# A change to a kernel

A Trainium2 kernel in raw Bass. Each change is traced through the code before it is run; then its result is given, and at the end why.

## The inputs

From the reference program:

~~~python
kernel_name = 'mk_lm_tower_d1_tok_ids1024_r4_34e422'
~~~

The reference program's inputs, by name, type and shape:

~~~text
x: int32 [16, 128]
L0_tok_level_emb: float32 [32, 256]
L0_attn_Wq: float32 [256, 256]
L0_attn_bq: float32 [256]
L0_attn_Wk: float32 [256, 64]
L0_attn_bk: float32 [64]
L0_attn_Wv: float32 [256, 64]
L0_attn_bv: float32 [64]
L0_attn_Wo: float32 [256, 256]
L0_attn_bo: float32 [256]
L0_ffn_W1: float32 [1024, 256]
L0_ffn_b1: float32 [1024]
L0_ffn_W2: float32 [256, 1024]
L0_ffn_b2: float32 [256]
~~~

## The kernel

This version passes the check below. Parts that the changes do not touch are left out, as marked.

~~~python
from contextlib import ExitStack
import concourse.bass as bass
from concourse import mybir
F32 = mybir.dt.float32
F32R = mybir.dt.float32r
BF16 = mybir.dt.bfloat16
I32 = mybir.dt.int32
ALU = mybir.AluOpType
ACT = mybir.ActivationFunctionType
AX_X = mybir.AxisListType.X
P = 128
OPEN_TOKENS = (40, 91, 123)
# ... lines 13 to 15 left out
ABSENT = -1e30
def level_tower(nc, x, emb, Wq, bq, Wk, bk, Wv, bv, Wo, bo, W1, b1, W2, b2, out):
    B, S = x.shape
    L, D = emb.shape
    KVD = Wk.shape[1]
    HD = 16
    KV = KVD // HD
    G = D // HD // KV
    F = W1.shape[0]
    KC = D // P
    FC = F // P
    BG = P // L
    NG = B // BG
    HALF = NG // 2
    H2 = G // 2
    GB = BG * KV
    RH = HALF * P
    VW = KVD + KV
    SCALE = float(HD) ** -0.5
    assert S == P and L == 32 and D == 2 * P and G == 4 and KV == 4 and NG == 4 and F % P == 0
    ctx = ExitStack()
    with ctx:
        def sb(name, shape, dt=F32):
            return ctx.enter_context(nc.sbuf_tensor(name, shape, dt))
        def sem(name):
            return ctx.enter_context(nc.semaphore(name))
        pswt = [ctx.enter_context(nc.psum_tensor(f"pswt{i}", [P, 512], F32)) for i in range(2)]
        psmisc = [ctx.enter_context(nc.psum_tensor(f"psmisc{i}", [P, 512], F32)) for i in range(2)]
        psg = [ctx.enter_context(nc.psum_tensor(f"psg{i}", [P, 512], F32)) for i in range(NG)]
        tok3 = sb("tok3", [3 * B, S], I32)
        emb1 = sb("emb1", [L, D])
        emb4 = sb("emb4", [P, D])
        wq = sb("wq", [P, KC, D])
# ... lines 49 to 58 stand in the diff
        b2_bc = sb("b2_bc", [P, D])
        b1c = sb("b1c", [P, FC])
        w1 = sb("w1", [P, FC, D])
# ... lines 62 to 73 stand in the diff
        pidx = sb("pidx", [P, 1], I32)
        pint = sb("pint", [P, 4], I32)
        pnum = sb("pnum", [P, 4])
        pm64 = sb("pm64", [P, 1])
        lowrow = sb("lowrow", [P, 1])
        ridx = sb("ridx", [P, P], I32)
        jdx = sb("jdx", [P, GB], I32)
        jlev = sb("jlev", [P, P], I32)
        jseq = sb("jseq", [B, P], I32)
        opc = sb("opc", [3 * B, 2])
# ... lines 84 to 88 left out
        opened = sb("opened", [3 * B, S])
        drop = sb("drop", [3 * B, 2 * S], BF16)
        clip = sb("clip", [B, 2 * S])
        lev = sb("lev", [B, 2 * S], BF16)
        ends = sb("ends", [B, 4])
        endx = sb("endx", [B, 2, P], BF16)
        oh = sb("oh", [P, NG, S], F32R)
# ... lines 96 to 102 stand in the diff
        rs1 = sb("rs1", [L, 1])
        xn1 = sb("xn1", [L, D])
        xT1 = sb("xT1", [P, KC, L])
        xT4 = sb("xT4", [P, KC, BG, L])
        qs = sb("qs", [P, P], F32R)
        ktm = sb("ktm", [P, P])
        khi = sb("khi", [P, P], F32R)
        klo = sb("klo", [P, P], F32R)
        vo = sb("vo", [P, VW])
        voc = sb("voc", [P, B, VW])
# ... lines 113 to 118 left out
        et = sb("et", [P, NG, BG, P])
        rec = sb("rec", [P, NG, GB])
        cn = sb("cn", [P, NG, BG * KVD])
# ... lines 122 to 129 stand in the diff
        rs2 = sb("rs2", [P, NG])
        xn2 = sb("xn2", [P, NG, D])
        xhi = sb("xhi", [P, KC, NG, P], F32R)
        xlo = sb("xlo", [P, KC, NG, P], F32R)
# ... lines 134 to 137 left out
        sg = sb("sg", [P, 2, 2048], BF16)
        tern = sb("tern", [P, 2, 2048], BF16)
        w1T = sb("w1T", [P, FC, KC, P], F32R)
        w2T = sb("w2T", [P, FC, D], F32R)
        NHR = 4
        NH = 2 * FC
# ... lines 144 to 152 stand in the diff
        d_w1 = [sem(f"d_w1_{i}") for i in range(2)]
        d_w2 = [sem(f"d_w2_{i}") for i in range(2)]
        d_wo = [sem(f"d_wo_{i}") for i in range(4)]
        d_out = sem("d_out")
        c_ones = sem("c_ones")
        c_iota = sem("c_iota")
        c_misc = sem("c_misc")
        c_pnum = sem("c_pnum")
        c_ident = sem("c_ident")
# ... lines 162 to 167 stand in the diff
        c_rep = sem("c_rep")
        c_clip = sem("c_clip")
# ... lines 170 to 173 left out
        v_zero = sem("v_zero")
# ... lines 175 to 180 left out
        v_ends = sem("v_ends")
# ... lines 182 to 188 left out
        p_cnt = sem("p_cnt")
        v_cpos = sem("v_cpos")
# ... lines 191 to 195 left out
        p_xT1 = sem("p_xT1")
        a_xT1 = sem("a_xT1")
# ... lines 198 to 204 stand in the diff
        v_ktm = sem("v_ktm")
        v_khi = sem("v_khi")
# ... lines 207 to 219 left out
        p_et = sem("p_et")
        a_exp = sem("a_exp")
        p_ctx = sem("p_ctx")
        v_rec = sem("v_rec")
# ... lines 224 to 235 stand in the diff
        g_rs2 = sem("g_rs2")
        v_xn2 = sem("v_xn2")
        p_xT2 = sem("p_xT2")
        a_xhi = sem("a_xhi")
# ... lines 240 to 246 stand in the diff
        v_tern = sem("v_tern")
        p_wt = sem("p_wt")
        a_wt = sem("a_wt")
        p_f1 = sem("p_f1")
        a_hr = sem("a_hr")
        a_hh = sem("a_hh")
# ... lines 253 to 261 stand in the diff
        ROUND_ON_VECTOR = (0, 1, 2, 5, 6, 8, 11, 12, 14)
        def rounded_by_act(n):
# ... lines 264 to 267 left out
        w1_rows = W1.rearrange("(p j) d -> p j d", j=FC)
        w2_rows = W2.rearrange("(c p) f -> p c f", p=P)
        wo_rows = Wo.rearrange("(k a e d) n -> a e k d n", k=KV, a=2, e=H2)
        def halves(w, i):
# ... lines 272 to 288 stand in the diff
                c = slice(i * FC // 2, (i + 1) * FC // 2)
                sp.dma_start(w1[:, c, :], w1_rows[:, c, :]).then_inc(d_w1[i], 16)
            for i in range(2):
                sp.dma_start(w2[:, i, :], w2_rows[:, i, :]).then_inc(d_w2[i], 16)
            for a in range(2):
                for e in range(H2):
                    sp.dma_start(wo[64 * a:64 * a + 64, e, :], wo_rows[a, e]).then_inc(d_wo[2 * a + e], 16)
            sp.dma_start(emb4[:], emb.unsqueeze(0).to_broadcast([BG, L, D])).then_inc(d_emb4, 16)
            sp.dma_start(bo_bc[:], bo.unsqueeze(0).to_broadcast([P, D])).then_inc(d_bo, 16)
            sp.dma_start(b1c[:], b1.rearrange("(p j) -> p j", j=FC)).then_inc(d_b1, 16)
            sp.dma_start(b2_bc[:], b2.unsqueeze(0).to_broadcast([P, D])).then_inc(d_b2, 16)
            out_t = out.rearrange("b s d -> s b d")
            for g in range(NG):
                for e in range(2):
                    if e == 0:
                        sp.wait_ge(a_out, g + 1)
                    else:
                        sp.wait_ge(v_out, g + 1)
                    b0 = g * BG + 2 * e
                    sp.dma_start(out_t[:, b0:b0 + 2, :], osb[:, g, 2 * e:2 * e + 2, :]).then_inc(d_out, 16)
            sp.wait_ge(d_out, 16 * 2 * NG)
        @block.gpsimd
        def _(pool):
# ... lines 312 to 317 left out
            nc.gpsimd.memset(clip[:].rearrange("b (s e) -> b s e", e=2)[:, :, 0:1], float(1 - L)).then_inc(c_clip, 1)
            nc.gpsimd.iota(jseq[:], pattern=[[BG, NG], [0, 2], [1, BG], [0, KV]], base=0, channel_multiplier=0).then_inc(c_iota, 1)
            nc.gpsimd.iota(jlev[:], pattern=[[0, KV], [1, L]], base=0, channel_multiplier=0).then_inc(c_iota, 1)
            nc.gpsimd.memset(ones[:], 1.0).then_inc(c_ones, 1)
            nc.gpsimd.memset(ones16[:], 1.0).then_inc(c_ones, 1)
            pool.wait_ge(v_ve1, 1)
            pool.wait_ge(c_misc, 1)
            nc.gpsimd.tensor_tensor(rs1[:], ve1[:], mhalf[0:L, :], ALU.pow).then_inc(g_rs1, 1)
            pool.wait_ge(d_wq, 16)
            nc.gpsimd.tensor_copy(wqh[:, 1].rearrange("p a (e k d) -> p (a e) k d", e=2, k=KV),
                                  wq[:, 1, :].rearrange("p (k h d) -> p h k d", k=KV, h=G)).then_inc(g_wqh, 1)
            nc.gpsimd.memset(reset[:], 0.0).then_inc(c_reset, 1)
            pool.wait_ge(c_reset, 1)
            for i in range(2):
                nc.gpsimd.memset(reset[:, i].rearrange("p (k l) -> p k l", l=L)[:, :, i:i + 1], ABSENT).then_inc(c_reset, 1)
            pool.wait_ge(a_xT1, 1)
            nc.gpsimd.tensor_copy(xT4[:], xT1[:].unsqueeze(2).to_broadcast([P, KC, BG, L])).then_inc(g_xT4, 1)
            pool.wait_ge(c_pnum, 1)
            nc.gpsimd.tensor_scalar(rep[:], jlev[:], pnum[:, 0:1], None, ALU.is_equal).then_inc(c_rep, 1)
# ... lines 337 to 349 stand in the diff
                c = slice(h * HALF, (h + 1) * HALF)
                pool.wait_ge(v_ve2, (h + 1) * HALF)
# ... lines 352 to 367 stand in the diff
            act.wait_ge(v_warm, 2)
            nc.scalar.activation(tiny[0:1, 1:2], tiny[0:1, 0:1], ACT.Exp).then_inc(a_table, 1)
            def q_columns(k):
                return (wqh[:, k].rearrange("p a (e k d) -> p (a e) k d", e=2, k=KV),
                        wq[:, k, :].rearrange("p (k h d) -> p h k d", k=KV, h=G))
            act.wait_ge(d_wk, 16)
# ... lines 374 to 382 stand in the diff
                act.wait_ge(p_q, 1)
                c = slice(64 * i, 64 * i + 64)
                nc.scalar.activation(qs[c, :].rearrange("p (a e l) -> p a e l", a=2, e=2)[:, :, i, :],
                                     psg[3][c, 0:2 * L].rearrange("p (a l) -> p a l", a=2), ACT.Copy).then_inc(a_qhi, 1)
            def prefix_out():
                act.wait_ge(p_pmT, 1)
                nc.scalar.activation(pmT[:].rearrange("p v n -> p (v n)"), psmisc[0][:, 0:2 * P], ACT.Copy).then_inc(a_pmT, 1)
            def max_hi():
                act.wait_ge(p_max, 1)
                nc.scalar.activation(mhi[:], psmisc[1][:, 0:P], ACT.Copy).then_inc(a_mhi, 1)
            def magnitudes(w, i):
                act.wait_ge((d_w1, d_w2)[w][i], 16)
                nc.scalar.activation(aw[:, w, i * 1024:(i + 1) * 1024], halves(w, i), ACT.Abs,
                                     accum_out=asum[:, 2 * w + i:2 * w + i + 1]).then_inc(a_abs, 1)
            def weights_out(u):
                act.wait_ge(p_wt, u + 1)
                src = (pswt, psg)[u // 4][u % 2][:, :]
                j = 2 * (u % 4)
                if u < 4:
# ... lines 402 to 420 stand in the diff
                                     ACT.Copy).then_inc(a_xhi, 1)
            def hidden(h, j):
                n = h * FC + j
# ... lines 424 to 426 left out
                if n >= NHR:
                    act.wait_ge(v_hl, n - NHR + 1)
# ... lines 429 to 437 stand in the diff
                    ins = nc.scalar.activation(osb[:, g, b, :], out_banks(g)[b][:, 0:D], ACT.Copy)
                ins.then_inc(a_out, 1)
            query_hi(0)
            query_hi(1)
            magnitudes(0, 0)
# ... lines 443 to 466 stand in the diff
            magnitudes(1, 0)
            ctx_out(3)
# ... lines 469 to 492 left out
            hidden(1, 4)
            hidden(1, 5)
# ... lines 495 to 502 stand in the diff
        def _(dve):
            V = nc.vector
            V.memset(warm[:], 0.0).then_inc(v_warm, 1)
            V.memset(tiny[:], 0.0).then_inc(v_warm, 1)
            V.memset(opc[:, 0:1], float(OPEN_TOKENS[2])).then_inc(c_opc, 1)
            V.memset(opc[:, 1:2], float(CLOSE_TOKENS[2])).then_inc(c_opc, 1)
            V.memset(drop[:], 0.0).then_inc(v_zero, 1)
            dve.wait_ge(c_opc, 2)
            V.memset(opc[0:2 * B, 0:1], float(OPEN_TOKENS[1])).then_inc(c_opc, 1)
            V.memset(opc[0:2 * B, 1:2], float(CLOSE_TOKENS[1])).then_inc(c_opc, 1)
            dve.wait_ge(c_iota, 1)
            V.tensor_scalar(pint[:, 0:1], pidx[:], L - 1, None, ALU.bitwise_and).then_inc(c_mod, 1)
            V.tensor_scalar(pint[:, 1:2], pidx[:], 4, KV - 1, ALU.logical_shift_right, ALU.bitwise_and).then_inc(c_mod, 1)
# ... lines 516 to 518 left out
            V.memset(opc[0:B, 0:1], float(OPEN_TOKENS[0])).then_inc(c_opc, 1)
            V.memset(opc[0:B, 1:2], float(CLOSE_TOKENS[0])).then_inc(c_opc, 1)
            dve.wait_ge(c_mod, 4)
            V.tensor_copy(pnum[:], pint[:]).then_inc(c_pnum, 1)
            dve.wait_ge(c_iota, 2)
            V.tensor_scalar(identf[:], ridx[:], float(P), None, ALU.is_equal).then_inc(c_ident, 1)
# ... lines 525 to 530 stand in the diff
            V.tensor_scalar(lowrow[:], pnum[:, 0:1], GB - 0.5, -1.0, ALU.is_gt, ALU.mult).then_inc(c_row, 1)
            dve.wait_ge(d_emb, 16)
# ... lines 533 to 535 left out
            V.tensor_scalar(opened[:], tok3[:], opc[:, 0:1], None, ALU.is_equal).then_inc(v_cmp, 1)
# ... lines 537 to 539 left out
            dve.wait_ge(v_zero, 1)
            V.scalar_tensor_tensor(drop[:].rearrange("b (s e) -> b s e", e=2)[:, :, 0], tok3[:], opc[:, 1:2], opened[:],
                                   ALU.is_equal, ALU.subtract).then_inc(v_drop, 1)
            dve.wait_ge(v_mv1, 1)
            V.tensor_scalar(ve1[:], mv1[:, 1:2], EPS / EMB_SCALE ** 2, None, ALU.add).then_inc(v_ve1, 1)
            V.tensor_scalar(selb[:].rearrange("p (n l) -> p n l", l=L), jdx[0:B, :].unsqueeze(2).to_broadcast([B, GB, L]),
                            pnum[0:B, 0:1], None, ALU.is_equal).then_inc(c_selb, 1)
            dve.wait_ge(c_iota, 4)
            V.tensor_scalar(sele[:], jseq[:], pnum[0:B, 0:1], None, ALU.is_equal).then_inc(c_sele, 1)
            def norm_table():
                dve.wait_ge(g_rs1, 1)
                V.tensor_scalar(xn1[:], emb1[:], mv1[:, 0:1], rs1[:, 0:1], ALU.subtract, ALU.mult).then_inc(v_xn1, 1)
            levels = lev[:].rearrange("b (s e) -> b s e", e=2)[:, :, 1]
            def level_scan():
                dve.wait_ge(p_drop, 1)
                dve.wait_ge(c_clip, 2)
                V.tensor_tensor_scan(lev[:], pswt[1][0:B, 0:2 * S], clip[:], 0.0, ALU.subtract, ALU.max).then_inc(v_lev, 1)
            def level_ends():
                dve.wait_ge(v_lev, 1)
                V.tensor_reduce(ends[:, 0:1], levels, AX_X, ALU.max).then_inc(v_ends, 1)
                V.tensor_reduce(ends[:, 1:2], levels, AX_X, ALU.min).then_inc(v_ends, 1)
            def end_codes():
                dve.wait_ge(v_ends, 2)
                for i in range(2):
                    V.scalar_tensor_tensor(ends[:, 2 + i:3 + i], ends[:, 1:2], (64.0, -64.0)[i], ends[:, 0:1],
                                           ALU.mult, ALU.add).then_inc(v_code, 1)
            def end_columns():
                dve.wait_ge(c_sele, 1)
# ... lines 568 to 579 stand in the diff
            def key_lo():
                dve.wait_ge(v_khi, 1)
                V.tensor_tensor(klo[:], ktm[:], khi[:].bitcast(F32), ALU.subtract).then_inc(v_klo, 1)
            def query_lo(i):
                c = slice(64 * i, 64 * i + 64)
                o = slice(64 - 64 * i, P - 64 * i)
                dve.wait_ge(a_qhi, i + 1)
                V.tensor_tensor(qs[o, :].rearrange("p (a e l) -> p a e l", a=2, e=2)[:, :, i, :],
                                psg[3][c, 0:2 * L].rearrange("p (a l) -> p a l", a=2),
                                qs[c, :].bitcast(F32).rearrange("p (a e l) -> p a e l", a=2, e=2)[:, :, i, :],
                                ALU.subtract).then_inc(v_qlo, 1)
            def level_onehot(i):
                dve.wait_ge(p_lev, 1)
                V.tensor_scalar(oh[:, 2 * i:2 * i + 2, :].rearrange("p g s -> p (g s)"), pswt[0][:, 256 * i:256 * (i + 1)], pnum[:, 0:1],
                                None, ALU.is_equal).then_inc(v_oh, 1)
            def level_counts(i):
                dve.wait_ge(v_oh, i + 1)
                V.tensor_reduce(cnt[:, 2 * i:2 * i + 2], oh[:, 2 * i:2 * i + 2, :].bitcast(F32), AX_X, ALU.add).then_inc(v_cnt, 1)
            def count_blocks():
                dve.wait_ge(v_cnt, 2)
                V.tensor_tensor(cb[:], cnt[:].unsqueeze(2).to_broadcast([P, NG, BG]),
                                bm[:].unsqueeze(1).to_broadcast([P, NG, BG]), ALU.mult).then_inc(v_cb, 1)
            def top_onehot(i):
                dve.wait_ge(p_ends, 1)
                dve.wait_ge(c_row, 1)
                V.scalar_tensor_tensor(top[:, i, :].rearrange("p (n k) -> p n k", k=KV),
                                       pswt[1][:, i * P:(i + 1) * P].rearrange("p (n k) -> p n k", k=KV),
                                       pnum[:, 0:1] if i == 0 else pm64[:, 0:1], bm[:].unsqueeze(1).to_broadcast([P, P // KV, KV]),
                                       ALU.is_equal, ALU.mult).then_inc(v_top, 1)
            def prefix_max(i):
                dve.wait_ge(p_s, 1)
                dve.wait_ge(c_reset, 3)
# ... lines 612 to 621 stand in the diff
                V.tensor_tensor(vo[:, 0:KVD].rearrange("p (k d) -> p k d", k=KV),
                                pswt[0][:, 0:KVD].rearrange("p (k d) -> p k d", k=KV),
                                bm[:].unsqueeze(2).to_broadcast([P, KV, HD]), ALU.mult).then_inc(v_vo, 1)
                V.tensor_copy(vo[:, KVD:VW], bm[:]).then_inc(v_vo, 1)
            def max_parts():
# ... lines 627 to 635 stand in the diff
                                ALU.mult, ALU.add).then_inc(v_part, 1)
                dve.wait_ge(v_part, w + 1)
# ... lines 638 to 644 stand in the diff
                dve.wait_ge(p_ctx, g + 1)
                src = psg[g][:, 0:BG * VW].rearrange("p (b v) -> p b v", b=BG)
                V.reciprocal(rec[:, g, :].rearrange("p (b k) -> p b k", b=BG), src[:, :, KVD:VW]).then_inc(v_rec, 1)
            def normalise(g):
                src = psg[g][:, 0:BG * VW].rearrange("p (b v) -> p b v", b=BG)
                dve.wait_ge(v_rec, g + 1)
                V.tensor_tensor(cn[:, g, :].rearrange("p (b k d) -> p b k d", b=BG, k=KV),
# ... lines 652 to 663 stand in the diff
                V.scalar_tensor_tensor(eb[:], emb4[:], EMB_SCALE, bo_bc[:], ALU.mult, ALU.add).then_inc(v_eb, 1)
            def add_table(g):
# ... lines 666 to 668 left out
                V.tensor_tensor(hq[:, g, :], psg[g][:, 0:D], eb[:], ALU.add).then_inc(v_hq, 1)
# ... lines 670 to 675 left out
            def variance_eps(g):
                dve.wait_ge(v_mv2, g + 1)
                V.tensor_scalar(ve2[:, g:g + 1], mv2[:, g, 1:2], EPS, None, ALU.add).then_inc(v_ve2, 1)
            def norm_rows(g):
                dve.wait_ge(g_rs2, g // HALF + 1)
                V.tensor_scalar(xn2[:, g, :], hq[:, g, :], mv2[:, g, 0:1], rs2[:, g:g + 1], ALU.subtract, ALU.mult).then_inc(v_xn2, 1)
            def x_lo(g):
                dve.wait_ge(a_xhi, g + 1)
                V.tensor_tensor(xlo[:, :, g, :], psg[g][:, 0:KC * P].rearrange("p (k n) -> p k n", k=KC),
                                xhi[:, :, g, :].bitcast(F32), ALU.subtract).then_inc(v_xlo, 1)
            def hidden_lo(h, j):
                n = h * FC + j
# ... lines 688 to 690 left out
                    dve.wait_ge(v_hh, rounded_by_dve(n))
# ... lines 692 to 708 stand in the diff
                    ins = V.tensor_copy(osb[:, g, b, :], out_banks(g)[b][:, 0:D])
                ins.then_inc(v_out, 1)
# ... lines 711 to 714 left out
            end_columns()
# ... lines 716 to 721 stand in the diff
            top_onehot(0)
# ... lines 723 to 726 left out
            level_counts(0)
# ... lines 728 to 738 stand in the diff
            ternary(0, 1)
            inverse_sums(0)
            ternary(0, 2)
# ... lines 742 to 751 stand in the diff
            row_moments(0)
# ... lines 753 to 759 stand in the diff
            normalise(3)
            norm_rows(0)
# ... lines 762 to 768 stand in the diff
            variance_eps(2)
# ... lines 770 to 787 left out
            hidden_lo(0, 5)
# ... lines 789 to 798 stand in the diff
            hidden_lo(1, 5)
# ... lines 800 to 807 stand in the diff
        def _(pe):
            mm = nc.tensor.matmul
            def warm_up(n):
                for _ in range(n):
                    mm(psg[0][:, :], warm[:, 0:P], warm[:], start=True, stop=True)
            def drops():
                pe.wait_ge(v_drop, 1)
                pe.wait_ge(c_seld, 1)
                mm(pswt[1][0:B, 0:2 * S], seld[:], drop[:], start=True, stop=True).then_inc(p_drop, 1)
            def table_t():
                pe.wait_ge(v_xn1, 1)
                pe.wait_ge(c_ident, 1)
# ... lines 820 to 833 stand in the diff
                levels = lev[:].rearrange("b (s e) -> b s e", e=2)[:, :, 1]
                for g in range(NG):
                    ins = mm(pswt[0][:, g * S:(g + 1) * S], selb[:, g * P:(g + 1) * P], levels, start=True, stop=True)
                ins.then_inc(p_lev, 1)
            def keys():
# ... lines 839 to 845 stand in the diff
                pe.wait_ge(a_wqh, 1)
                pe.wait_ge(g_wqh, 1)
                for a in range(2):
                    for k in range(KC):
                        ins = mm(psg[3][:, a * L:(a + 1) * L], wqh[:, k, a, :], xT1[:, k, :], start=False, stop=(k == KC - 1),
                                 skip_group_check=True)
                ins.then_inc(p_q, 1)
            def level_ends():
                pe.wait_ge(v_endx, 2)
                pe.wait_ge(c_ones, 2)
                mm(pswt[1][:, 0:2 * P], ones16[:], endx[:].rearrange("p i n -> p (i n)"), start=True, stop=True).then_inc(p_ends, 1)
            def values():
                pe.wait_ge(v_oh, 2)
                pe.wait_ge(d_bv, 16)
                mm(pswt[0][:, 0:KVD], ones[0:1, :], bvr[:], start=True, stop=False)
                pe.wait_ge(d_wv, 16)
                pe.wait_ge(g_xT4, 1)
                for k in range(KC):
                    mm(pswt[0][:, 0:KVD], xT4[:, k].rearrange("p b l -> p (b l)"), wv[:, k, :], start=False, stop=(k == KC - 1))
            def counts():
                pe.wait_ge(v_cb, 1)
                pe.wait_ge(c_rep, 1)
                mm(pswt[0][:, KVD:KVD + B], rep[:], cb[:].rearrange("p g b -> p (g b)"), start=True, stop=True).then_inc(p_cnt, 1)
            def scores():
                pe.wait_ge(v_klo, 1)
                pe.wait_ge(v_qlo, 2)
                mm(psmisc[1][:, 0:P], qs[:], khi[:], start=True, stop=False)
                mm(psmisc[1][:, 0:P], qs[:], klo[:], start=False, stop=True).then_inc(p_s, 1)
            def prefix_t():
                for i in range(2):
                    pe.wait_ge(v_pmx, i + 1)
                    ins = nc.tensor.transpose(psmisc[0][:, i * P:(i + 1) * P], pmx[:, i, :], identf[:])
                ins.then_inc(p_pmT, 1)
            def maxima():
                pe.wait_ge(a_pmT, 1)
                pe.wait_ge(v_top, 2)
                for i in range(2):
                    ins = mm(psmisc[1][:, 0:P], top[:, i, :], pmT[:, i, :], start=(i == 0), stop=(i == 1))
                ins.then_inc(p_max, 1)
# ... lines 885 to 891 stand in the diff
                for b in range(BG):
                    for g in range(NG):
                        q = slice(L * g, L * (g + 1))
                        ins = mm(psg[g][:, b * P:(b + 1) * P], sel[q, b * P:(b + 1) * P], ms[q, :], start=False, stop=True,
                                 skip_group_check=True)
# ... lines 897 to 914 stand in the diff
                for e in range(H2):
                    ins = mm(psg[g][:, 0:D], cT[:, g, e].rearrange("p b l -> p (b l)"), wo[:, e, :], start=(e == 0), stop=(e == H2 - 1))
                ins.then_inc(p_wo, 1)
            def rows_t(g):
                pe.wait_ge(v_xn2, g + 1)
                for k in range(KC):
                    ins = nc.tensor.transpose(psg[g][:, k * P:(k + 1) * P], xn2[:, g, k * P:(k + 1) * P], identf[:])
                ins.then_inc(p_xT2, 1)
            def abs_total(w):
# ... lines 924 to 928 left out
                mm(psmisc[1][:, 500:502], ones[:], asum[:, 2 * w:2 * w + 2], start=True, stop=True).then_inc(p_gam[w], 1)
            def weights_t(u):
# ... lines 931 to 942 left out
                for jj in range(2):
                    for k in range(KC):
                        j = 2 * i + jj
                        if w == 0:
                            src = tern[:, 0, j * D + k * P:j * D + (k + 1) * P]
                        else:
                            src = tern[:, 1, k * F:(k + 1) * F].rearrange("p (f j) -> p j f", j=FC)[:, j]
                        ins = mm((pswt, psg)[w][u % 2][:, (jj * KC + k) * P:(jj * KC + k + 1) * P], src, ident2[:],
                                 start=True, stop=True)
                ins.then_inc(p_wt, 1)
            def ffn1(h, j):
                n = h * FC + j
# ... lines 955 to 958 left out
                if j == 0:
                    pe.wait_ge(v_xlo, HALF * (h + 1))
# ... lines 961 to 964 left out
                for m, part in enumerate((xhi, xlo)):
                    for k in range(KC):
# ... lines 967 to 993 stand in the diff
                if g == NG - 1 and b == 0:
                    pe.wait_ge(a_hr, NH)
                    pe.wait_ge(a_hh, rounded_by_act(NH - 1))
                elif g == NG - 1 and b == 3:
                    pe.wait_ge(a_out, g)
# ... lines 999 to 1012 stand in the diff
            queries()
# ... lines 1014 to 1072 left out
            ffn2(7, 0)
            ffn1(1, 2)
# ... lines 1075 to 1081 stand in the diff
            spread(0, 1)
            spread(0, 2)
# ... lines 1084 to 1090 left out
            spread(1, 3)
            ffn1(1, 6)
# ... lines 1093 to 1099 stand in the diff
            ffn2(1, 3)
            ffn2(5, 2)
# ... lines 1102 to 1135 left out
~~~

## The check

Each version is built for the chip and then run in the instruction-level simulator with its race detector on. The run must end, and the outputs must be finite and agree with the reference within bounds. A version can fail by a data race, a semaphore race, a deadlock, NaN or inf, wrong values, a read of memory that it has not written, or a refusal by the build. The simulator fills memory that was never written with NaN and refuses most reads of bytes that still belong to an earlier tile.

## Change 1, to the kernel above

~~~diff
--- before.py
+++ after.py
@@ -49,10 +49,9 @@
         wqh = sb("wqh", [P, KC, 2, P])
         wk1 = sb("wk1", [P, KC, KVD])
         wk = sb("wk", [P, KC, 2, KVD])
-        bkr = sb("bkr", [1, 2, KVD])
-        bqr = sb("bqr", [1, 2, P])
+        bkc = sb("bkc", [P, 1])
+        bq2 = sb("bq2", [2, P])
         wv = sb("wv", [P, KC, KVD])
-        brow = sb("brow", [1, D])
         bvr = sb("bvr", [1, KVD])
         wo = sb("wo", [P, H2, D])
         bo_bc = sb("bo_bc", [P, D])
@@ -62,12 +61,15 @@
         w2 = sb("w2", [P, KC, F])
         identf = sb("identf", [P, P])
         ident2 = sb("ident2", [P, P], BF16)
-        identr = sb("identr", [P, P], F32R)
         ones = sb("ones", [P, P])
         sel = sb("sel", [P, 512], F32R)
         selb = sb("selb", [B, 512], BF16)
         seld = sb("seld", [3 * B, B], BF16)
         sele = sb("sele", [B, P], BF16)
+        seln = sb("seln", [B, B], BF16)
+        two = sb("two", [2, 2 * L])
+        above = sb("above", [B, P])
+        gone = sb("gone", [B, P], BF16)
         ones16 = sb("ones16", [B, P], BF16)
         bm = sb("bm", [P, BG])
         km = sb("km", [P, KV])
@@ -96,7 +98,6 @@
         cnt = sb("cnt", [P, NG])
         cb = sb("cb", [P, NG, BG], BF16)
         cpos = sb("cpos", [P, B])
-        cabs = sb("cabs", [P, B])
         st1 = sb("st1", [L, 6])
         mv1 = sb("mv1", [L, 2])
         ve1 = sb("ve1", [L, 1])
@@ -122,8 +123,6 @@
         cT = sb("cT", [P, NG, H2, BG, L])
         hq = sb("hq", [P, NG, D])
         hb = sb("hb", [P, NG, D])
-        hbh = sb("hbh", [P, NG, D], F32R)
-        hbl = sb("hbl", [P, NG, D], F32R)
         st2 = sb("st2", [P, NG, 6])
         mv2 = sb("mv2", [P, NG, 2])
         ve2 = sb("ve2", [P, NG])
@@ -144,9 +143,7 @@
         hr = sb("hr", [P, NHR, RH])
         hh = sb("hh", [P, NH, RH], F32R)
         hl = sb("hl", [P, NH, RH], F32R)
-        fin = sb("fin", [P, HALF, D])
-        fhi = sb("fhi", [P, NG, D], F32R)
-        flo = sb("flo", [P, NG, D], F32R)
+        fin = sb("fin", [P, NG, D])
         osb = aw[:].rearrange("p w n -> p (w n)").rearrange("p (g b d) -> p g b d", g=NG, b=BG)
         d_tok, d_emb, d_emb4, d_wq, d_wk, d_wv, d_bq, d_bk, d_bv = (sem("d_" + n) for n in "tok emb emb4 wq wk wv bq bk bv".split())
         d_bo, d_b1, d_b2 = (sem("d_" + n) for n in "bo b1 b2".split())
@@ -162,6 +159,10 @@
         c_seld = sem("c_seld")
         c_selb = sem("c_selb")
         c_sele = sem("c_sele")
+        c_seln = sem("c_seln")
+        c_two = sem("c_two")
+        v_above = sem("v_above")
+        v_gone = sem("v_gone")
         c_sel = sem("c_sel")
         c_bm = sem("c_bm")
         c_mod = sem("c_mod")
@@ -198,7 +199,6 @@
         a_wk = sem("a_wk")
         a_wqh = sem("a_wqh")
         g_wqh = sem("g_wqh")
-        a_bqr = sem("a_bqr")
         g_xT4 = sem("g_xT4")
         p_k = sem("p_k")
         p_q = sem("p_q")
@@ -224,12 +224,9 @@
         v_cn = sem("v_cn")
         p_cT = sem("p_cT")
         a_cT = sem("a_cT")
-        v_cT = sem("v_cT")
         p_wo = sem("p_wo")
         v_hq = sem("v_hq")
         g_hb = sem("g_hb")
-        g_hbh = sem("g_hbh")
-        g_hbl = sem("g_hbl")
         v_st2 = sem("v_st2")
         v_mv2 = sem("v_mv2")
         v_ve2 = sem("v_ve2")
@@ -240,7 +237,6 @@
         v_xlo = sem("v_xlo")
         a_abs = sem("a_abs")
         v_sgn = sem("v_sgn")
-        g_sgn = sem("g_sgn")
         p_gam = [sem(f"p_gam{i}") for i in range(2)]
         v_part = sem("v_part")
         v_thr = sem("v_thr")
@@ -253,9 +249,7 @@
         v_hh = sem("v_hh")
         v_hl = sem("v_hl")
         p_acc = sem("p_acc")
-        a_fhi = sem("a_fhi")
-        v_sumf = sem("v_sumf")
-        v_flo = sem("v_flo")
+        v_fin = sem("v_fin")
         p_out = sem("p_out")
         a_out = sem("a_out")
         v_out = sem("v_out")
@@ -272,17 +266,13 @@
             return w1[:, i * FC // 2:(i + 1) * FC // 2, :].rearrange("p j d -> p (j d)") if w == 0 else w2[:, i, :]
         def out_banks(g):
             return psg if g < NG - 1 else [pswt[0], pswt[1], psmisc[0], psg[0]]
-        def ctx_halves(g, c, a):
-            src = psg[g][64 * c:64 * c + 64, 0:D].rearrange("p (b a e l) -> p a e b l", b=2, a=2, e=H2)
-            dst = cT[64 * a:64 * a + 64, g].rearrange("p e (b c) l -> p c e b l", c=2)
-            return src[:, a], dst[:, c]
         @block.sync
         def _(sp):
             sp.dma_start(emb1[:], emb).then_inc(d_emb, 16)
             sp.dma_start(wk1[:], Wk.rearrange("(c p) n -> p c n", p=P)).then_inc(d_wk, 16)
             sp.dma_start(wq[:], Wq.rearrange("(c p) n -> p c n", p=P)).then_inc(d_wq, 16)
-            sp.dma_start(bkr[:], bk.unsqueeze(0).unsqueeze(0).to_broadcast([1, 2, KVD])).then_inc(d_bk, 16)
-            sp.dma_start(brow[:], bq.unsqueeze(0)).then_inc(d_bq, 16)
+            sp.dma_start(bkc[:], bk.unsqueeze(0).unsqueeze(2).to_broadcast([2, KVD, 1])).then_inc(d_bk, 16)
+            sp.dma_start(bq2[:], bq.rearrange("(k a e d) -> a e k d", k=KV, a=2, e=2)).then_inc(d_bq, 16)
             sp.dma_start(wv[:], Wv.rearrange("(c p) n -> p c n", p=P)).then_inc(d_wv, 16)
             sp.dma_start(bvr[:], bv.unsqueeze(0)).then_inc(d_bv, 16)
             for i in range(2):
@@ -337,13 +327,11 @@
             nc.gpsimd.tensor_scalar(sel[:].rearrange("p (n l) -> p n l", l=L), jdx[:].unsqueeze(2).to_broadcast([P, GB, L]),
                                     pnum[:, 3:4], -1.0, ALU.is_equal, ALU.mult).then_inc(c_sel, 1)
             pool.wait_ge(v_vo, 2)
-            pool.wait_ge(v_cpos, 2)
+            pool.wait_ge(v_cpos, 1)
             for g in range(NG):
                 bs = slice(g * BG, (g + 1) * BG)
                 nc.gpsimd.tensor_tensor(voc[:, bs, :], vo[:].unsqueeze(1).to_broadcast([P, BG, VW]),
                                         cpos[:, bs].unsqueeze(2).to_broadcast([P, BG, VW]), ALU.mult).then_inc(g_voc, 1)
-            pool.wait_ge(d_w2[0], 16)
-            nc.gpsimd.tensor_scalar(sg[:, 1, 0:1024], halves(1, 0), 0.0, 0.5, ALU.is_ge, ALU.subtract).then_inc(g_sgn, 1)
             pool.wait_ge(d_b2, 16)
             for h in range(NG // HALF):
                 gs = range(h * HALF, (h + 1) * HALF)
@@ -352,16 +340,6 @@
                 nc.gpsimd.tensor_tensor(rs2[:, c], ve2[:, c], mhalf[:].to_broadcast([P, HALF]), ALU.pow).then_inc(g_rs2, 1)
                 for g in gs:
                     nc.gpsimd.tensor_tensor(hb[:, g, :], hq[:, g, :], b2_bc[:], ALU.add).then_inc(g_hb, 1)
-                if h == 0:
-                    pool.wait_ge(d_w2[1], 16)
-                    nc.gpsimd.tensor_scalar(sg[:, 1, 1024:2048], halves(1, 1), 0.0, 0.5, ALU.is_ge, ALU.subtract).then_inc(g_sgn, 1)
-                    continue
-                for g in gs:
-                    pool.wait_ge(g_hb, g + 1)
-                    nc.gpsimd.tensor_copy(hbh[:, g, :], hb[:, g, :]).then_inc(g_hbh, 1)
-                for g in gs:
-                    pool.wait_ge(g_hbh, g - HALF + 1)
-                    nc.gpsimd.tensor_tensor(hbl[:, g, :], hb[:, g, :], hbh[:, g, :].bitcast(F32), ALU.subtract).then_inc(g_hbl, 1)
         @block.scalar
         def _(act):
             act.dma_start(tok3[:], x.unsqueeze(0).to_broadcast([3, B, S])).then_inc(d_tok, 16)
@@ -374,9 +352,6 @@
             nc.scalar.activation(wk[:], wk1[:].unsqueeze(2).to_broadcast([P, KC, 2, KVD]), ACT.Copy).then_inc(a_wk, 1)
             act.wait_ge(d_wq, 16)
             nc.scalar.activation(*q_columns(0), ACT.Copy).then_inc(a_wqh, 1)
-            act.wait_ge(d_bq, 16)
-            nc.scalar.activation(bqr[:].rearrange("p a (e k d) -> p (a e) k d", e=2, k=KV), brow[:].rearrange("p (k h d) -> p h k d", k=KV, h=G),
-                                 ACT.Copy).then_inc(a_bqr, 1)
             act.wait_ge(p_xT1, 1)
             nc.scalar.activation(xT1[:].rearrange("p k l -> p (k l)"), psmisc[0][:, 0:KC * L], ACT.Copy).then_inc(a_xT1, 1)
             def query_hi(i):
@@ -402,19 +377,12 @@
                     nc.scalar.activation(w1T[:, j:j + 2, :, :].rearrange("p j k f -> p (j k f)"), src, ACT.Copy).then_inc(a_wt, 1)
                 else:
                     nc.scalar.activation(w2T[:, j:j + 2, :].rearrange("p j d -> p (j d)"), src, ACT.Copy).then_inc(a_wt, 1)
-            def exps(g, b):
-                if g == 0 and b == 0:
-                    act.wait_ge(p_et, 1)
-                    act.wait_ge(v_cpos, 1)
-                n = g * BG + b
-                nc.scalar.activation(et[:, g, b, :], psg[g][:, b * P:(b + 1) * P], ACT.Exp,
-                                     bias=cabs[:, n:n + 1]).then_inc(a_exp, 1)
+            def exps(g):
+                act.wait_ge(p_et, 1)
+                nc.scalar.activation(et[:, g].rearrange("p b n -> p (b n)"), psg[g][:, :], ACT.Exp).then_inc(a_exp, 1)
             def ctx_out(g):
                 act.wait_ge(p_cT, g + 1)
-                for a in range(2):
-                    src, dst = ctx_halves(g, 0, a)
-                    ins = nc.scalar.activation(dst, src, ACT.Copy)
-                ins.then_inc(a_cT, 1)
+                nc.scalar.activation(cT[:, g].rearrange("p e b l -> p (e b l)"), psg[g][:, 0:D], ACT.Copy).then_inc(a_cT, 1)
             def x_hi(g):
                 act.wait_ge(p_xT2, g + 1)
                 nc.scalar.activation(xhi[:, :, g, :], psg[g][:, 0:KC * P].rearrange("p (k n) -> p k n", k=KC),
@@ -429,9 +397,6 @@
                 nc.scalar.activation(hr[:, n % NHR, :], pswt[n % 2][:, 0:RH], ACT.Relu, bias=b1c[:, j:j + 1]).then_inc(a_hr, 1)
                 if n not in ROUND_ON_VECTOR:
                     nc.scalar.activation(hh[:, n, :], pswt[n % 2][:, 0:RH], ACT.Relu, bias=b1c[:, j:j + 1]).then_inc(a_hh, 1)
-            def final_hi(g):
-                act.wait_ge(p_acc, g + 1)
-                nc.scalar.activation(fhi[:, g, :], psmisc[g % 2][:, 0:D], ACT.Copy).then_inc(a_fhi, 1)
             def result(g):
                 for b in range(2):
                     act.wait_ge(p_out, g * BG + b + 1)
@@ -443,24 +408,12 @@
             prefix_out()
             max_hi()
             magnitudes(0, 1)
-            exps(0, 0)
-            exps(0, 1)
-            exps(0, 2)
-            exps(0, 3)
-            exps(1, 0)
-            exps(1, 1)
-            exps(1, 2)
-            exps(1, 3)
-            exps(2, 0)
-            exps(2, 1)
+            exps(0)
+            exps(1)
+            exps(2)
             ctx_out(0)
-            exps(2, 2)
-            exps(2, 3)
             ctx_out(1)
-            exps(3, 0)
-            exps(3, 1)
-            exps(3, 2)
-            exps(3, 3)
+            exps(3)
             weights_out(0)
             ctx_out(2)
             weights_out(1)
@@ -495,8 +448,6 @@
             result(1)
             hidden(1, 6)
             hidden(1, 7)
-            final_hi(2)
-            final_hi(3)
             result(2)
             result(3)
         @block.vector
@@ -525,6 +476,9 @@
             dve.wait_ge(c_pnum, 1)
             dve.wait_ge(c_iota, 3)
             V.tensor_scalar(seld[:], jdx[0:3 * B, :], pnum[0:3 * B, 3:4], None, ALU.is_equal).then_inc(c_seld, 1)
+            V.tensor_scalar(two[:].rearrange("p (a l) -> p a l", a=2), jdx[0:2, 0:2].unsqueeze(2).to_broadcast([2, 2, L]),
+                            pnum[0:2, 0:1], None, ALU.is_equal).then_inc(c_two, 1)
+            V.tensor_scalar(seln[:], jdx[0:B, :], pnum[0:B, 0:1], ABSENT, ALU.is_equal, ALU.mult).then_inc(c_seln, 1)
             V.tensor_scalar(km[:], jdx[:, 0:KV], pnum[:, 1:2], SCALE, ALU.is_equal, ALU.mult).then_inc(c_bm, 1)
             V.tensor_scalar(bm[:], jdx[:, 0:KV], pnum[:, 2:3], None, ALU.is_equal).then_inc(c_bm, 1)
             V.tensor_scalar(pm64[:], pnum[:, 0:1], -64.0, None, ALU.add).then_inc(c_row, 1)
@@ -568,12 +522,19 @@
                 for i in range(2):
                     dve.wait_ge(v_code, i + 1)
                     V.tensor_scalar(endx[:, i, :], sele[:], ends[:, 2 + i:3 + i], None, ALU.mult).then_inc(v_endx, 1)
+            def gone_levels():
+                dve.wait_ge(v_ends, 2)
+                dve.wait_ge(c_iota, 5)
+                V.tensor_scalar(above[:], jlev[0:B, :], ends[:, 0:1], None, ALU.is_gt).then_inc(v_above, 1)
+                dve.wait_ge(v_above, 1)
+                V.scalar_tensor_tensor(gone[:], jlev[0:B, :], ends[:, 1:2], above[:], ALU.is_lt, ALU.add).then_inc(v_gone, 1)
             def key_blocks():
                 dve.wait_ge(c_bm, 2)
                 dve.wait_ge(p_k, 1)
-                V.tensor_tensor(ktm[:].rearrange("p (k l) -> p k l", k=KV),
-                                psmisc[1][:, 0:L].unsqueeze(1).to_broadcast([P, KV, L]),
-                                km[:].unsqueeze(2).to_broadcast([P, KV, L]), ALU.mult).then_inc(v_ktm, 1)
+                dve.wait_ge(d_bk, 16)
+                V.scalar_tensor_tensor(ktm[:].rearrange("p (k l) -> p k l", k=KV),
+                                       psmisc[1][:, 0:L].unsqueeze(1).to_broadcast([P, KV, L]), bkc[:, 0:1],
+                                       km[:].unsqueeze(2).to_broadcast([P, KV, L]), ALU.add, ALU.mult).then_inc(v_ktm, 1)
             def key_hi():
                 dve.wait_ge(v_ktm, 1)
                 V.tensor_copy(khi[:], ktm[:]).then_inc(v_khi, 1)
@@ -612,10 +573,6 @@
                 V.tensor_tensor_scan(pmx[:, i, :], reset[:, i, :], psmisc[1][:, 0:P], ABSENT, ALU.add, ALU.max).then_inc(v_pmx, 1)
             def identities():
                 V.tensor_scalar(ident2[:], ridx[:], float(P), 2.0, ALU.is_equal, ALU.mult).then_inc(c_ident, 1)
-                V.tensor_scalar(identr[:], ridx[:], float(P), None, ALU.is_equal).then_inc(c_ident, 1)
-            def absent():
-                dve.wait_ge(p_cnt, 1)
-                V.tensor_scalar(cabs[:], pswt[0][:, KVD:KVD + B], 0.5, ABSENT, ALU.is_lt, ALU.mult).then_inc(v_cpos, 1)
             def values():
                 dve.wait_ge(p_cnt, 1)
                 V.tensor_copy(cpos[:], pswt[0][:, KVD:KVD + B]).then_inc(v_cpos, 1)
@@ -627,9 +584,9 @@
                 dve.wait_ge(c_row, 2)
                 dve.wait_ge(a_mhi, 1)
                 V.scalar_tensor_tensor(ms[:], mhi[:].bitcast(F32), lowrow[:, 0:1], psmisc[1][:, 0:P], ALU.mult, ALU.add).then_inc(v_ms, 1)
-            def signs(i):
-                dve.wait_ge(d_w1[i], 16)
-                V.tensor_scalar(sg[:, 0, i * 1024:(i + 1) * 1024], halves(0, i), 0.0, 0.5, ALU.is_ge, ALU.subtract).then_inc(v_sgn, 1)
+            def signs(w, i):
+                dve.wait_ge((d_w1, d_w2)[w][i], 16)
+                V.tensor_scalar(sg[:, w, i * 1024:(i + 1) * 1024], halves(w, i), 0.0, 0.5, ALU.is_ge, ALU.subtract).then_inc(v_sgn, 1)
             def threshold(w):
                 dve.wait_ge(p_gam[w], 1)
                 V.tensor_scalar(gam[:, 2 * w:2 * w + 2], psmisc[1][:, 500:502], 0.5 / (D * F), 0.25 * EPS,
@@ -638,7 +595,7 @@
                 V.tensor_tensor(thr[:, w:w + 1], gam[:, 2 * w:2 * w + 1], gam[:, 2 * w + 1:2 * w + 2], ALU.add).then_inc(v_thr, 1)
             def ternary(w, q):
                 dve.wait_ge(v_thr, w + 1)
-                dve.wait_ge((v_sgn, g_sgn)[w], q // 2 + 1)
+                dve.wait_ge(v_sgn, 2 * w + q // 2 + 1)
                 c = slice(512 * q, 512 * q + 512)
                 V.scalar_tensor_tensor(tern[:, w, c], aw[:, w, c], thr[:, w:w + 1], sg[:, w, c], ALU.is_gt, ALU.mult).then_inc(v_tern, 1)
             def inverse_sums(g):
@@ -652,12 +609,6 @@
                                 src[:, :, 0:KVD].rearrange("p b (k d) -> p b k d", k=KV),
                                 rec[:, g, :].rearrange("p (b k) -> p b k", b=BG).unsqueeze(3).to_broadcast([P, BG, KV, HD]),
                                 ALU.mult).then_inc(v_cn, 1)
-            def ctx_out(g):
-                dve.wait_ge(p_cT, g + 1)
-                for a in range(2):
-                    src, dst = ctx_halves(g, 1, a)
-                    ins = V.tensor_copy(dst, src)
-                ins.then_inc(v_cT, 1)
             def table_bias():
                 dve.wait_ge(d_bo, 16)
                 dve.wait_ge(d_emb4, 16)
@@ -692,17 +643,10 @@
                 else:
                     dve.wait_ge(a_hh, rounded_by_act(n))
                 V.tensor_tensor(hl[:, n, :], hr[:, n % NHR, :], hh[:, n, :].bitcast(F32), ALU.subtract).then_inc(v_hl, 1)
-            def final_lo(g):
-                if g < HALF:
-                    dve.wait_ge(p_acc, g + 1)
-                    dve.wait_ge(g_hb, g + 1)
-                    for dst in (fhi, fin):
-                        V.tensor_tensor(dst[:, g, :], psmisc[g % 2][:, 0:D], hb[:, g, :], ALU.add).then_inc(v_sumf, 1)
-                    dve.wait_ge(v_sumf, 2 * (g + 1))
-                    V.tensor_tensor(flo[:, g, :], fin[:, g, :], fhi[:, g, :].bitcast(F32), ALU.subtract).then_inc(v_flo, 1)
-                else:
-                    dve.wait_ge(a_fhi, g - HALF + 1)
-                    V.tensor_tensor(flo[:, g, :], psmisc[g % 2][:, 0:D], fhi[:, g, :].bitcast(F32), ALU.subtract).then_inc(v_flo, 1)
+            def final(g):
+                dve.wait_ge(p_acc, g + 1)
+                dve.wait_ge(g_hb, g + 1)
+                V.tensor_tensor(fin[:, g, :], psmisc[g % 2][:, 0:D], hb[:, g, :], ALU.add).then_inc(v_fin, 1)
             def result(g):
                 for b in range(2, BG):
                     dve.wait_ge(p_out, g * BG + b + 1)
@@ -716,6 +660,7 @@
             key_blocks()
             key_hi()
             key_lo()
+            gone_levels()
             level_onehot(0)
             query_lo(0)
             query_lo(1)
@@ -728,11 +673,12 @@
             level_counts(1)
             count_blocks()
             identities()
-            signs(0)
-            absent()
+            signs(0, 0)
             values()
             max_parts()
-            signs(1)
+            signs(0, 1)
+            signs(1, 0)
+            signs(1, 1)
             table_bias()
             threshold(0)
             ternary(0, 0)
@@ -742,10 +688,8 @@
             normalise(0)
             inverse_sums(1)
             normalise(1)
-            ctx_out(0)
             ternary(0, 3)
             inverse_sums(2)
-            ctx_out(1)
             add_table(0)
             row_stats(0)
             normalise(2)
@@ -753,7 +697,6 @@
             variance_eps(0)
             add_table(1)
             row_stats(1)
-            ctx_out(2)
             row_moments(1)
             variance_eps(1)
             inverse_sums(3)
@@ -762,7 +705,6 @@
             norm_rows(1)
             add_table(2)
             x_lo(0)
-            ctx_out(3)
             x_lo(1)
             row_stats(2)
             row_moments(2)
@@ -789,10 +731,10 @@
             hidden_lo(0, 6)
             hidden_lo(0, 7)
             hidden_lo(1, 0)
-            final_lo(0)
+            final(0)
             hidden_lo(1, 1)
             hidden_lo(1, 2)
-            final_lo(1)
+            final(1)
             result(0)
             hidden_lo(1, 3)
             hidden_lo(1, 4)
@@ -800,8 +742,8 @@
             result(1)
             hidden_lo(1, 6)
             hidden_lo(1, 7)
-            final_lo(2)
-            final_lo(3)
+            final(2)
+            final(3)
             result(2)
             result(3)
         @block.tensor
@@ -820,14 +762,10 @@
                 for k in range(KC):
                     ins = nc.tensor.transpose(psmisc[0][:, k * L:(k + 1) * L], xn1[:, k * P:(k + 1) * P], identf[0:L, 0:L])
                 ins.then_inc(p_xT1, 1)
-            def key_bias():
-                pe.wait_ge(c_ones, 1)
-                pe.wait_ge(d_bk, 16)
-                mm(psmisc[1][:, 0:L], bkr[:].rearrange("p r n -> p (r n)"), ones[0:1, 0:L], start=True, stop=False)
             def query_bias():
-                pe.wait_ge(a_bqr, 1)
-                for a in range(2):
-                    mm(psg[3][:, a * L:(a + 1) * L], bqr[:, a], ones[0:1, 0:L], start=(a == 0), stop=False, skip_group_check=True)
+                pe.wait_ge(c_two, 1)
+                pe.wait_ge(d_bq, 16)
+                mm(psg[3][:, 0:2 * L], bq2[:], two[:], start=True, stop=False, skip_group_check=True)
             def levels_out():
                 pe.wait_ge(v_lev, 1)
                 pe.wait_ge(c_selb, 1)
@@ -839,7 +777,7 @@
                 pe.wait_ge(a_xT1, 1)
                 pe.wait_ge(a_wk, 1)
                 for k in range(KC):
-                    ins = mm(psmisc[1][:, 0:L], wk[:, k].rearrange("p r n -> p (r n)"), xT1[:, k, :], start=False, stop=(k == KC - 1))
+                    ins = mm(psmisc[1][:, 0:L], wk[:, k].rearrange("p r n -> p (r n)"), xT1[:, k, :], start=(k == 0), stop=(k == KC - 1))
                 ins.then_inc(p_k, 1)
             def queries():
                 pe.wait_ge(a_xT1, 1)
@@ -885,7 +823,11 @@
             def scores_t(g):
                 rhs = qs[:].unsqueeze(1).to_broadcast([P, BG, P])
                 mm(psg[g][:, :], khi[:], rhs, start=True, stop=False)
-                mm(psg[g][:, :], klo[:], rhs, start=False, stop=True)
+                mm(psg[g][:, :], klo[:], rhs, start=False, stop=False)
+                if g == 0:
+                    pe.wait_ge(c_seln, 1)
+                    pe.wait_ge(v_gone, 1)
+                mm(psg[g][:, :], gone[:], seln[:, g * BG:(g + 1) * BG].unsqueeze(2).to_broadcast([B, BG, P]), start=False, stop=True)
             def less_max():
                 pe.wait_ge(v_ms, 1)
                 pe.wait_ge(c_sel, 1)
@@ -897,18 +839,20 @@
                 ins.then_inc(p_et, 1)
             def context(g):
                 pe.wait_ge(g_voc, g + 1)
-                pe.wait_ge(a_exp, BG * (g + 1))
+                pe.wait_ge(a_exp, g + 1)
                 for b in range(BG):
                     ins = mm(psg[g][:, b * VW:(b + 1) * VW], et[:, g, b, :], voc[:, g * BG + b, :], start=True, stop=True)
                 ins.then_inc(p_ctx, 1)
             def context_t(g):
                 pe.wait_ge(v_cn, g + 1)
-                for b in range(2):
-                    ins = nc.tensor.transpose(psg[g][:, b * P:(b + 1) * P], cn[:, g, b * P:(b + 1) * P], identf[:])
+                dst = psg[g][:, 0:D].rearrange("p (e b l) -> p b e l", e=H2, b=BG)
+                for b in range(BG):
+                    for a in range(2):
+                        q = slice(64 * a, 64 * a + 64)
+                        ins = mm(dst[q, b], cn[q, g, b * KVD:(b + 1) * KVD], identf[q, q], start=True, stop=True)
                 ins.then_inc(p_cT, 1)
             def out_proj(g):
                 pe.wait_ge(a_cT, g + 1)
-                pe.wait_ge(v_cT, g + 1)
                 if g == 0:
                     for i in range(4):
                         pe.wait_ge(d_wo[i], 16)
@@ -967,27 +911,22 @@
                         ins = mm(pswt[n % 2][:, 0:RH], w1T[:, j, k, :], part[:, k, HALF * h:HALF * (h + 1), :].rearrange("p g n -> p (g n)"),
                                  start=(m == 0 and k == 0), stop=(m == 1 and k == KC - 1))
                 ins.then_inc(p_f1, 1)
-            def residual(g):
-                pe.wait_ge(g_hbl, g - HALF + 1)
-                if g == HALF:
-                    pe.wait_ge(c_ident, 3)
-                pe.wait_ge(v_sumf, 2 * (g - HALF + 1))
-                mm(psmisc[g % HALF][:, 0:D], identr[:], hbh[:, g, :], start=True, stop=False)
-                mm(psmisc[g % HALF][:, 0:D], identr[:], hbl[:, g, :], start=False, stop=False)
             def ffn2(j, g):
                 n = g // HALF * FC + j
                 r = g % HALF
                 pe.wait_ge(v_hl, n + 1)
+                if j == 0 and g >= HALF:
+                    pe.wait_ge(v_fin, g - HALF + 1)
                 if g < HALF and j % 2 == 0:
                     pe.wait_ge(a_wt, 5 + j // 2)
                 for m, part in enumerate((hh, hl)):
                     ins = mm(psmisc[r][:, 0:D], part[:, n, r * P:(r + 1) * P], w2T[:, j, :],
-                             start=(g < HALF and j == 0 and m == 0), stop=(j == FC - 1 and m == 1))
+                             start=(j == 0 and m == 0), stop=(j == FC - 1 and m == 1))
                 if j == FC - 1:
                     ins.then_inc(p_acc, 1)
             def spread(g, b):
                 if b == 0:
-                    pe.wait_ge(v_flo, g + 1)
+                    pe.wait_ge(v_fin, g + 1)
                 if g == 0 and b == 0:
                     pe.wait_ge(a_wt, 8)
                     pe.wait_ge(v_xlo, NG)
@@ -999,14 +938,12 @@
                 elif 1 <= g < NG - 1 and b % 2 == 0:
                     pe.wait_ge((a_out, v_out)[b // 2], g)
                 q = slice(L * b, L * (b + 1))
-                mm(out_banks(g)[b][:, 0:D], oh[q, g, :], fhi[q, g, :], start=True, stop=False)
-                mm(out_banks(g)[b][:, 0:D], oh[q, g, :], flo[q, g, :], start=False, stop=True).then_inc(p_out, 1)
+                mm(out_banks(g)[b][:, 0:D], oh[q, g, :].bitcast(F32), fin[q, g, :], start=True, stop=True).then_inc(p_out, 1)
             pe.wait_ge(v_warm, 1)
             warm_up(5)
             drops()
             warm_up(2)
             table_t()
-            key_bias()
             query_bias()
             levels_out()
             keys()
@@ -1075,7 +1012,6 @@
             ffn1(1, 3)
             ffn2(4, 1)
             ffn2(5, 1)
-            residual(2)
             ffn2(6, 1)
             ffn2(7, 1)
             spread(0, 0)
@@ -1093,7 +1029,6 @@
             ffn1(1, 7)
             ffn2(1, 2)
             ffn2(2, 2)
-            residual(3)
             ffn2(3, 2)
             ffn2(4, 2)
             ffn2(0, 3)
~~~

### Trace

1. The hunks in order.
- Buffers: `bkr`, `bqr`, `brow`, `identr`, `cabs`, `hbh`, `hbl`, `fhi`, `flo` go. `bkc`, `bq2`, `seln`, `two`, `above`, `gone` come. `fin` grows to NG rows.
- Semaphores: `c_seln`, `c_two`, `v_above`, `v_gone`, `v_fin` come. `a_bqr`, `v_cT`, `g_hbh`, `g_hbl`, `g_sgn`, `a_fhi`, `v_sumf`, `v_flo` go.
- SP: the two bias loads change shape.
- Pool: waits `v_cpos` 1, and loses the w2 signs and the split of `hb`.
- ACT: one `exps(g)` per bank, a whole `ctx_out`, no `final_hi`.
- DVE: `seln`, `two`, `gone_levels`, key bias inside `key_blocks`, all four `signs`, `final`.
- PE: new `query_bias`, `keys` starts its own group, `scores_t` gains a third matmul, `context_t` becomes eight matmuls, no `residual`, and `spread` is one fp32 matmul.

2. Key bias. `bkc` receives `[2, KVD, 1]`, 128 values, one per partition, in order r*64+n. `wk[:, k].rearrange("p r n -> p (r n)")` puts the same order on the output partitions. `keys` has `start=(k == 0)`, so trip 0 clears and trip 1 adds. The DVE operation gives (k + bk)*km. Previously the bias was in PSUM before the multiply, so the result is the same. It has one PSUM tensor, one SBUF tensor and an SBUF pointer scalar starting at partition 0. `dve.wait_ge(d_bk, 16)` closes the write before read.

3. Query bias. `two[p, a*32+l]` is 1 where a == p, from `jdx[0:2, 0:2]` against `pnum[0:2, 0:1]`, after `c_pnum` 1 and `c_iota` 3. The matmul with K=2 gives out[m, a*32+l] = bq2[a, m]. Columns m are ordered e, k, d, as `q_columns` orders `wqh`. It starts one group over 64 columns, and `queries` adds with `start=False`. Waits `c_two` 1 and `d_bq` 16 cover both operands.

4. Is the `bq2` load legal? Its source is a, e, k, d with sizes 2, 2, 4, 16 and strides 32, 16, 64, 1. The destination is [2, 128]. Unequal shapes with equal element counts already occur (`wo[64*a:..., e, :]` from a `[4, 16, 256]` view). Here e and k do not merge in the source, and a is a partition step in the destination. The last run of 16 floats is contiguous and a is dimension 0 of the SBUF side. The Trainium skill does not say how many dimensions a plain DMA may carry. This stays an open risk.

5. Removed `key_bias` also carried `c_ones` 1. `level_ends` on PE waits `c_ones` 2 before its own use of `ones16`. The printed `values` uses `ones[0:1, :]` after `v_oh` 2; the PE position of `level_ends` is left out. `v_oh` follows `level_onehot(1)`. The old `key_bias` stood before `keys`, so the question is whether `ones` is still ordered. The Pool memset of `ones` stands before `g_rs1`; ACT, PE and DVE reach `keys` through `xn1`. The Pool pow follows on the same queue. `pool.wait_ge(g_xT4)` style order is not needed if `level_ends` comes first. DVE `top_onehot(0)` waits `p_ends` 1 and precedes `level_counts(0)`. `values` shares `pswt[0]` and reaches `values` on DVE by `p_cnt`, which needs `v_cb`, so the counts come after `p_ends`. The placement of `values` itself is left out, so this is probable rather than shown.

6. The mask. The scan gives levels clipped to 0..31 and changing by at most one, so levels between the minimum and the maximum occur, and levels outside do not. `above` is l > max. `gone` is (l < min) + above, so 0 or 1. `seln[b, n]` is -1e30 where n == b. For g=0 the third matmul adds -1e30 to rows (k l) of columns 0..511 for sequences 0..3; for g=3, `seln[:, 12:16]`. Rows of `gone` use the `jlev` order k, l, the order of `ktm`. Absent levels also have count zero in `cpos`, so exp only has to be finite, and it gives 0. B is 16 and GB is 16, so `jdx[0:B, :]` fits `[B, B]`.

7. Ordering of the mask. `dve.wait_ge(v_ends, 2)`, `c_iota` 5 and `v_above` 1 cover its inputs; `jlev` is the last printed iota. PE waits `c_seln` 1 and `v_gone` 1. Could this deadlock? `gone_levels` stands after `end_columns`, whose codes already need `v_ends` 2, and Pool emits `jlev` before any wait on DVE. It closes.

8. `exps`. Each ACTIVATE reads 512 columns of one bank after `p_et` 1. `context(g)` waits `a_exp` g+1, and only then overwrites `psg[g]`. ACT runs exps 0,1,2, ctx_out 0,1, exps 3. Formerly exps(3) also followed ctx_out(1), and exps(2) is now earlier, so no new cycle forms. Dropping ACT's `v_cpos` wait goes with dropping `cabs`; Pool's count 1 is met by `values`.

9. `context_t`. For a=0,b=0: K and M are partitions and columns 0..63, and the output goes to partitions 0..63, columns e*128+l. For a=1,b=3: rows 64..127, output partitions 64..127, columns e*128+96+l. Output [64a+(k d), e, b, l] = cn[64a+32e+l, b, k, d], which is the order of `wo` and `cT`. `start=True` clears bits only, and nothing here accumulates. Could the two row tiles collide in `psg[g]`? The AWS wording is wider, but the Trainium skill's PSUM page measured the error in one bank × quadrant; here the quadrants are disjoint. `v_cn` g+1 protects the earlier contents. `ctx_out` copies all 256 columns, then `out_proj` waits `a_cT`.

10. Signs. The DVE order is (0,0), (0,1), (1,0), (1,1), giving `v_sgn` 1..4. `ternary(1, 3)` waits 2+1+1 = 4, `ternary(0, 0)` waits 1. No producer remains on Pool.

11. The tail. `final(g)` waits `p_acc` g+1 and `g_hb` g+1, then writes `fin[:, g]`. `ffn2(0, 2)` waits `v_fin` 1 before restarting `psmisc[0]`; `ffn2(0, 3)` waits 2 for `psmisc[1]`. `final(0)` and `final(1)` precede the DVE results, so no cycle is printed. Groups 2 and 3 add `hb` in `final` instead of through `residual`, once each.

12. `spread(g, 0)` waits `v_fin` g+1. Both operands are fp32 and `oh` holds 0 and 1. For g=3, b=2 uses `psmisc[0]`, whose last reader `final(2)` is covered by `v_fin` 4. `psg[0]` at b=3 still waits `a_out` 3. `identities` now ends at `c_ident` 2, and the only wait for 3 went with `residual`.

13. Weighing. No printed line breaks an order or a value. The open points are the `bq2` load, which a builder might refuse, and the order of `ones`. The riskiest new access is the mask read in `scores_t`, closed by `pe.wait_ge(v_gone, 1)`. A pass is forecast, with a build refusal as the main alternative.

Verdict before the run: it passes the check (chance of passing: 69 in 100).

### Result

The version failed with a data race.

~~~text
PsumBankConflict: PSUM bank conflict (core 0): PE WRITE(psg2) and the earlier PE WRITE(psg2) both use PSUM bank 6, partitions 0-31, and nothing orders them: the earlier instruction is PE instruction #43 and engine PE is only synchronized with PE instructions through #40. PSUM collision: two Tensor Engine matmuls from different row tiles (stationary operands at SBUF partitions 0 and 64, tiling mode 32x128) write the same PSUM bank quadrant (partitions 0-127 and 0-127) without ordering. The PE array runs different row tiles of one tiling mode concurrently; on trn2 this is NRT error 1004 (PSUM_COLLISION) at 4 or more fp32 columns per matmul and silently wrong sums at 1-2 columns.
Prior Instruction I-641 :  PE Matmult out=[dt.float32@psg2_set:[[512, 128], [1, 512]]] in=[dt.bfloat16@seln_set+8:[[16, 16], [1, 4], [0, 128]], dt.bfloat16@gone_set:[[128, 16], [1, 128]]] start_tensor_calc=False stop_tensor_calc=True tile_size=(32, 128) tile_position=(0, 0) 
Current Instruction I-649 :  PE Matmult out=[dt.float32@psg2_set:[[512, 128], [1, 128]]] in=[dt.float32r@ms_set+8192:[[128, 32], [1, 128]], dt.float32r@sel_set+32768:[[512, 32], [1, 128]]] start_tensor_calc=False stop_tensor_calc=True tile_size=(32, 128) tile_position=(64, 0) 
  Fi
~~~

## Trying a fix

The message names two PE writes into bank 6, `psg2`. The earlier, I-641 (instruction #43), is the new mask matmul of `scores_t(2)`: `gone` and `seln` have 16 partitions, so it runs as row tile 0 of mode 32x128. The later, I-649, is the first `less_max` matmul on `psg[2]`, with `sel` and `ms` at partitions 64..95, row tile 64 of that mode. PE is synchronised only through #40. Before the change only the 128-row `khi` and `klo` matmuls stood there. The last line is cut after "Fi". The repair can keep the mask out of the 32-row mode, or order the pair. Zero-padding the mask to 128 rows adds no PE wait and covers banks 1 and 3 too. In `context_t` the row tiles write disjoint quadrants.

~~~diff
--- before.py
+++ after.py
@@ -67,8 +67,8 @@
         seld = sb("seld", [3 * B, B], BF16)
         sele = sb("sele", [B, P], BF16)
-        seln = sb("seln", [B, B], BF16)
+        seln = sb("seln", [P, B], BF16)
         two = sb("two", [2, 2 * L])
         above = sb("above", [B, P])
-        gone = sb("gone", [B, P], BF16)
+        gone = sb("gone", [P, P], BF16)
         ones16 = sb("ones16", [B, P], BF16)
         bm = sb("bm", [P, BG])
@@ -479,5 +479,5 @@
             V.tensor_scalar(two[:].rearrange("p (a l) -> p a l", a=2), jdx[0:2, 0:2].unsqueeze(2).to_broadcast([2, 2, L]),
                             pnum[0:2, 0:1], None, ALU.is_equal).then_inc(c_two, 1)
-            V.tensor_scalar(seln[:], jdx[0:B, :], pnum[0:B, 0:1], ABSENT, ALU.is_equal, ALU.mult).then_inc(c_seln, 1)
+            V.tensor_scalar(seln[:], jdx[:], pnum[:, 0:1], ABSENT, ALU.is_equal, ALU.mult).then_inc(c_seln, 1)
             V.tensor_scalar(km[:], jdx[:, 0:KV], pnum[:, 1:2], SCALE, ALU.is_equal, ALU.mult).then_inc(c_bm, 1)
             V.tensor_scalar(bm[:], jdx[:, 0:KV], pnum[:, 2:3], None, ALU.is_equal).then_inc(c_bm, 1)
@@ -524,9 +524,11 @@
                     V.tensor_scalar(endx[:, i, :], sele[:], ends[:, 2 + i:3 + i], None, ALU.mult).then_inc(v_endx, 1)
             def gone_levels():
+                V.memset(gone[:], 0.0).then_inc(v_gone, 1)
                 dve.wait_ge(v_ends, 2)
                 dve.wait_ge(c_iota, 5)
                 V.tensor_scalar(above[:], jlev[0:B, :], ends[:, 0:1], None, ALU.is_gt).then_inc(v_above, 1)
                 dve.wait_ge(v_above, 1)
-                V.scalar_tensor_tensor(gone[:], jlev[0:B, :], ends[:, 1:2], above[:], ALU.is_lt, ALU.add).then_inc(v_gone, 1)
+                dve.wait_ge(v_gone, 1)
+                V.scalar_tensor_tensor(gone[0:B, :], jlev[0:B, :], ends[:, 1:2], above[:], ALU.is_lt, ALU.add).then_inc(v_gone, 1)
             def key_blocks():
                 dve.wait_ge(c_bm, 2)
@@ -827,6 +829,6 @@
                 if g == 0:
                     pe.wait_ge(c_seln, 1)
-                    pe.wait_ge(v_gone, 1)
-                mm(psg[g][:, :], gone[:], seln[:, g * BG:(g + 1) * BG].unsqueeze(2).to_broadcast([B, BG, P]), start=False, stop=True)
+                    pe.wait_ge(v_gone, 2)
+                mm(psg[g][:, :], gone[:], seln[:, g * BG:(g + 1) * BG].unsqueeze(2).to_broadcast([P, BG, P]), start=False, stop=True)
             def less_max():
                 pe.wait_ge(v_ms, 1)
~~~

The mask matmul becomes a full 128-row one, like the `klo` matmul that stood before `less_max` and passed. Rows 16..127 of `gone` are zero, so the repeated matches in `seln`, caused by `pnum[:, 0:1]` counting modulo 32, add only zeros. The memset is waited for before rows 0..15 are overwritten, and PE waits for both counts. No partition needs more space. The main risk is a later fault in the changed tail or in `context_t`, which this run never reached. Chance of passing: 79 in 100.

The patched version passed the check.

The run confirms the patched version in the simulator; it was not run on a chip. The patch cures the fault: the mask matmul now spans all 128 rows, as `klo` does, so no pair of different row tiles is left between it and `less_max`. It gives up no part of the change and costs one DVE memset of `gone` with its wait. Where the fix speaks of "banks 1 and 3", it means `psg[1]` and `psg[3]`; since `psg2` is PSUM bank 6, those are PSUM banks 5 and 7. No other printed place needs mending.

## Why change 1 failed

The deciding rule is in the message and in the Trainium skill's PSUM page: different row tiles of one tiling mode may not write one bank × quadrant at the same time, and software must order them. PE queue order alone is not enough. Before the change, `scores_t` ended on a matmul with K=128, which shares rows with every later tile. For such writes at the same time the skill measured error 1004 at four or more fp32 columns.

The trace in hindsight. The false statement is in step 13: "No printed line breaks an order or a value", with `pe.wait_ge(v_gone, 1)` as the line that closes the risk of the mask. Steps 6 and 7 checked the values of `gone` and `seln` and the waits `c_seln` and `v_gone`, and in that they hold, but they were incomplete. None of the three derived the row tile from K=16, or looked at the next writer of the bank. The printed `sb("gone", [B, P], BF16)` beside `q = slice(L * g, L * (g + 1))` in `less_max` was enough to see the pair of different row tiles. The calls of `scores_t` and `less_max` are in left-out lines; that nothing orders this pair is shown by the message. Step 9 raised the row-tile question only for `context_t`, where the output quadrants are disjoint; the patched version keeps that code.

The risks left open in steps 4 and 5, the `bq2` load and the order of `ones`, are unchanged in the patched version, which built and ran without a report. So the build did not refuse the load, and the simulator found no race on `ones`; neither was tried on a chip.

To carry over. When a matmul that does not span all the row tiles of the array (K of 64 or less) is added as a writer of a PSUM bank, accumulating or not, work out its row tile and that of the neighbouring matmuls into the same bank and quadrants; different row tiles of one tiling mode need an ordering, even on the one PE queue.
